# A change to a kernel

A Trainium2 kernel in raw Bass. Each change is traced through the code before it is run; then its result is given, and at the end why.

## The inputs

From the reference program:

~~~python
kernel_name = 'mk_adj_preln_d4_adj_r2_cad9c5'
~~~

The reference program's inputs, by name, type and shape:

~~~text
x: float32 [16, 512, 128]
adj: float32 [512, 512]
L0_gnn_W1: float32 [128, 128]
L0_gnn_b1: float32 [128]
L0_gnn_W2: float32 [128, 128]
L0_gnn_b2: float32 [128]
L1_gnn_Wg0: float32 [128, 128]
L1_gnn_bg0: float32 [128]
L1_gnn_Wg1: float32 [128, 128]
L1_gnn_bg1: float32 [128]
L1_gnn_Wih: float32 [4, 512, 128]
L1_gnn_Whh: float32 [4, 512, 128]
L1_gnn_bih: float32 [4, 512]
L1_gnn_bhh: float32 [4, 512]
L2_gnn_W1: float32 [256, 128]
L2_gnn_b1: float32 [256]
L2_gnn_g1: float32 [256]
L2_gnn_be1: float32 [256]
L2_gnn_W2: float32 [128, 256]
L2_gnn_b2: float32 [128]
L2_gnn_g2: float32 [128]
L2_gnn_be2: float32 [128]
L3_gnn_Wqkv: float32 [128, 384]
L3_gnn_Wo: float32 [128, 128]
~~~

## The kernel

This version passes the check below. Parts that the changes do not touch are left out, as marked.

~~~python
from contextlib import ExitStack, contextmanager
import concourse.bass as bass
from concourse import mybir
F32=mybir.dt.float32
ALU=mybir.AluOpType
ACT=mybir.ActivationFunctionType
AX=mybir.AxisListType
P=128
N=512
NT=N//P
class Steps:
    def __init__(self, sem, base=0):
        self.sem, self.base, self.n = sem, base, 0
# ... lines 14 to 20 left out
def constants(nc, sem, ident, ones, below, sub):
    filled=sem("filled"); shaped=sem("shaped")
    with nc.Block() as block:
        @block.gpsimd
        def _(pool):
# ... lines 26 to 29 left out
            nc.gpsimd.affine_select(out=below[:],in_=below[:],compare_op=ALU.is_gt,fill=0.0,base=-1,pattern=[[P,NT],[-1,N]],channel_multiplier=1).then_inc(shaped,1)
            nc.gpsimd.affine_select(out=sub[:],in_=sub[:],compare_op=ALU.is_equal,fill=0.0,base=-1,pattern=[[P,NT],[-1,N]],channel_multiplier=1).then_inc(shaped,1)
            pool.wait_ge(shaped,3)
def laplacian(nc, sem, psum, ident, adj_dram, adj, adjT, deg, L):
    with ExitStack() as c:
        sb1=lambda n,s: c.enter_context(nc.sbuf_tensor(n,s,F32))
# ... lines 36 to 38 left out
        with nc.Block() as block:
# ... lines 40 to 62 left out
            def _(v):
                k=Steps(step)
                def link(ins):
                    k.inc(ins); v.wait_ge(step,k.at())
# ... lines 67 to 74 left out
                link(nc.vector.tensor_tensor(st[:,3,:],st[:,8,:],st[:,2,:],ALU.subtract))
# ... lines 76 to 79 left out
                link(nc.vector.reciprocal(st[:,5,:],st[:,4,:]))
# ... lines 81 to 83 left out
                link(nc.vector.reciprocal(st[:,6,:],st[:,5,:]))
# ... lines 85 to 96 left out
                for t in range(NT):
                    k.inc(nc.vector.scalar_tensor_tensor(out=L[:,t,:],in0=tmp[:,t,:],scalar=st[:,7,t:t+1],in1=row[:],op0=ALU.mult,op1=ALU.mult))
                    k.inc(nc.vector.tensor_tensor(LT[:,t,:],tmp2[:,t,:],row[:],ALU.mult))
                v.wait_ge(step,k.at())
                for t in range(NT):
                    link(nc.vector.scalar_tensor_tensor(out=L[:,t,:],in0=LT[:,t,:],scalar=st[:,7,t:t+1],in1=L[:,t,:],op0=ALU.mult,op1=ALU.add))
                for t in range(NT):
                    link(nc.vector.tensor_scalar(L[:,t,:],L[:,t,:],0.5,None,ALU.mult))
                for t in range(NT):
                    link(nc.vector.tensor_tensor(L[:,t,t*P:(t+1)*P],L[:,t,t*P:(t+1)*P],ident[:],ALU.subtract))
DIS=6+NT+8
PANEL=8
DELTA=1e-12
TINY=1e-30
def panel_block(p): return PANEL*p//P
def panel_lag(p): return (5,4,4,3)[panel_block(p)]
def update_from(p): return (1,1,2,2)[panel_block(p)]
def version(m):
    v=0
    while PANEL*(v+1)+panel_lag(v)<=m: v+=1
    return v
def slot(m):
    return PANEL-1-m%PANEL if m//PANEL%2==0 else PANEL+m%PANEL
def pending(m):
    s=[slot(q) for q in range(max(1,PANEL*version(m)),m)]
    return (min(s),max(s)+1) if s else None
def copies_of(v):
    return sum(NT-panel_block(p) for p in range(v))
def update_tile(m):
    p=m//PANEL-1
    if p<0: return None
    t=panel_block(p)+m%PANEL-update_from(p)
    return (p,t) if m%PANEL>=update_from(p) and t<NT else None
def products(m):
    return sum(1 for q in range(1,m+1) if pe_tiles(q))
def pe_tiles(m):
    b=m//P
    if b==NT-1: return range(NT-1,NT)
    return range(b+1,NT) if b<2 and not update_tile(m) else range(0)
def tridiagonalise(nc, sem, psum, ident, ones, below, sub, A0, A1_, V, tau, esub):
    with ExitStack() as c:
# ... lines 138 to 149 stand in the diff
        by_kind=lambda a: a[:,G_:CW].rearrange("p (e s) -> p e s",s=SPREAD)
        halves=lambda a: a[:,1:1+2*SLOTS].rearrange("p (e s) -> p e s",s=SLOTS)
        def pair_dots(m): return halves(psum[6]) if m<SEP else halves(psum[0]) if m<TAIL else by_kind(psum[1])
# ... lines 153 to 159 stand in the diff
                pe.wait_ge(x_ready,1)
                for t in range(NT):
                    nc.tensor.matmul(MA[t][:],ident[:],A0[:,t,:],start=True,stop=True).then_inc(master,1)
                def transposed(p):
                    lo=G_+PANEL*(p%2)
                    for t in range(panel_block(p),NT):
                        ins=nc.tensor.transpose(GT[0:SPREAD+PANEL,t*P:(t+1)*P],XG[:,t,lo:lo+SPREAD+PANEL],ident[:])
                    ins.then_inc(gt_ps,1)
                def updated(p, t):
                    c0=PANEL*p
                    pe.wait_ge(gt_copied,3*p+3)
                    pe.wait_ge(A_copied,copies_of(p))
                    nc.tensor.matmul(MA[t][:,c0:N],gta[:,t*P:(t+1)*P],gtb[:,c0:N],start=False,stop=True,skip_group_check=True).then_inc(up_ps,1)
                def pivot(m): return ident[:,m%P:m%P+1].broadcast_to([P,P])
                def last_slot(m): return G_+SPREAD+pending(m)[1] if pending(m) else G_
                for m in range(1,N):
                    b=m//P; a=A[version(m)%2]; L=pending(m); tiles=pe_tiles(m)
                    def product():
                        if not tiles: return
                        pe.wait_ge(A_copied,copies_of(version(m)))
                        if b<NT-1 and m>PANEL: pe.wait_ge(gt_copied,3*((m-1)//PANEL))
                        for t in tiles:
                            ins=nc.tensor.matmul(ax(m),a[:,t,TAIL:N],XG[:,t,X_:X_+1],start=t==tiles[0],stop=t==NT-1)
                        ins.then_inc(Ax_ps,1)
                    pe.wait_ge(x_ready,m)
                    if b<NT-1:
                        for t in range(b,NT):
                            ins=nc.tensor.transpose(XR[:,t*P:(t+1)*P],XG[:,t,X_:X_+1].broadcast_to([P,P]),ident[:])
                        ins.then_inc(xrow_ps,1)
                        if m>=SEP:
                            pe.wait_ge(nrm_ready,m); pe.wait_ge(kap_ready,m-1)
                            nc.tensor.matmul(NG[:,0:1],ones[:],gp[:,0:1],start=True,stop=True).then_inc(s2_ps,1)
                        if m>1: pe.wait_ge(ub_ready,m-1); pe.wait_ge(w_ready,m-1)
                        nc.tensor.matmul(ROWS[:,X_:last_slot(m)],pivot(m),XG[:,b,X_:last_slot(m)],start=True,stop=True).then_inc(sel_ps,1)
                        if m<SEP:
                            pe.wait_ge(nrm_ready,m)
                            if m>1: pe.wait_ge(kap_ready,m-1); pe.wait_ge(gp_ready,m-1)
                            nc.tensor.matmul(NG,ones[:],gp[:],start=True,stop=True).then_inc(s2_ps,1)
                        else:
                            pe.wait_ge(gp_ready,m-1)
                            nc.tensor.matmul(pair_dots(m),ones[:],halves(gp),start=True,stop=True).then_inc(g_ps,1)
                        product()
                        if update_tile(m): updated(*update_tile(m))
                        pe.wait_ge(dp_ready,m)
                        nc.tensor.matmul(dots(m),ones[:],dp[:],start=True,stop=True).then_inc(dot_ps,1)
                    else:
                        xx=XG[:,NT-1,X_:X_+1].broadcast_to([P,P])
                        pe.wait_ge(e_ready,m-TAIL+1)
                        if m==TAIL: pe.wait_ge(kap_ready,m-1)
                        nc.tensor.matmul(NG[:,0:2],xx,XG[:,NT-1,E_:X_+1],start=True,stop=True).then_inc(s2_ps,1)
                        pe.wait_ge(ub_ready,m-1); pe.wait_ge(w_ready,m-1)
                        nc.tensor.matmul(pair_dots(m)[:,:,L[0]:L[1]],xx,by_kind(XG[:,NT-1,:])[:,:,L[0]:L[1]],start=True,stop=True).then_inc(g_ps,1)
                        product()
                        if update_tile(m): updated(*update_tile(m))
                        pe.wait_ge(y_ready,m)
                        nc.tensor.matmul(dots(m),V[:,NT-1,m-1:m].broadcast_to([P,P]),XG[:,NT-1,Y_:Y_+2],start=True,stop=True).then_inc(dot_ps,1)
                    if TAIL<=m+1<N:
                        pe.wait_ge(ub_ready,m); pe.wait_ge(pc_ready,m)
                        nc.tensor.matmul(ROWS[:,PC_:last_slot(m+1)],pivot(m+1),XG[:,NT-1,PC_:last_slot(m+1)],start=True,stop=True).then_inc(sel_ps,1)
                    if m>=PANEL and m%PANEL==0:
                        pe.wait_ge(ub_ready,m)
                        transposed(m//PANEL-1)
                p=PANELS-1
                pe.wait_ge(w_ready,LAST); pe.wait_ge(ub_ready,LAST)
                transposed(p)
                updated(p,NT-1)
                for t in range(NT):
                    pe.wait_ge(squares,t+1)
                    ins=nc.tensor.matmul(XR[:],ones[:],dsub[:,t,:],start=t==0,stop=t==NT-1)
                ins.then_inc(rest_ps,1)
            @block.scalar
            def _(act):
                def rows_copied(p):
                    c0=panel_block(p)*P
                    act.wait_ge(gt_ps,p+1)
                    nc.scalar.copy(gta[:,c0:N],GT[0:SPREAD+PANEL,c0:N]).then_inc(gt_copied,1)
                    for dst,src in ((0,SPREAD),(SPREAD,0)):
                        nc.scalar.activation(gtb[dst:dst+PANEL,c0:N],GT[src:src+PANEL,c0:N],ACT.Copy,scale=-1.0).then_inc(gt_copied,1)
                def tile_copied(p, t):
                    c0=PANEL*(p-p%2)
                    act.wait_ge(up_ps,copies_of(p)+(t-panel_block(p)+1))
                    nc.scalar.copy(A[(p+1)%2][:,t,c0:N],MA[t][:,c0:N]).then_inc(A_copied,1)
                for m in range(1,N):
                    i=m-1; b=m//P; sl=slice(b,NT); u=m%2; U_=G_+slot(m); wide=b<NT-1
                    new_rows=m>PANEL and m%PANEL==1
                    if wide:
                        act.wait_ge(x_ready,m)
                        nc.scalar.activation(sq[:,2,sl],XG[:,sl,X_],ACT.Square,accum_out=gp[:,0:1]).then_inc(nrm_ready,1)
                    if new_rows and m<SEP: rows_copied(m//PANEL-1)
# ... lines 249 to 259 stand in the diff
                    nc.scalar.activation(ubh[:,sl],XG[:,sl,U_],ACT.Copy,scale=-0.5).then_inc(ubh_ready,1)
                    nc.scalar.copy(tau[:,i:i+1],s[:,u,T0:T0+1]).then_inc(kept,1)
                    nc.scalar.copy(esub[:,i:i+1],s[:,u,S_:S_+1]).then_inc(kept,1)
                p=PANELS-1
                rows_copied(p); tile_copied(p,NT-1)
                act.wait_ge(A_copied,copies_of(PANELS)); act.wait_ge(kept,2*LAST)
            @block.vector
            def _(v):
                k=Steps(ds)
                def link(ins):
                    k.inc(ins); v.wait_ge(ds,k.at())
                k.inc(nc.vector.memset(XG[:],0.0)); k.inc(nc.vector.memset(tiny[:],TINY)); k.inc(nc.vector.memset(gp[:],0.0))
                k.inc(nc.vector.memset(gta[:],0.0)); k.inc(nc.vector.memset(gtb[:],0.0))
                for b_ in (V[:],tau[:,N-1:N],esub[:,N-1:N]): k.inc(nc.vector.memset(b_,0.0))
                link(nc.vector.tensor_scalar(dsub[:],sub[:],DELTA,None,ALU.mult))
# ... lines 275 to 303 stand in the diff
                    x,y,cc=XG[:,sl,X_],XG[:,sl,Y_],XG[:,sl,C_]
                    ALPHA=ROWS[:,X_:X_+1] if wide else NG[:,0:1]
                    S2=NG[:,0:1] if wide else NG[:,1:2]
                    n=L[1]-L[0] if L else 0
                    pairs=lambda: XG[:,sl,G_:CW].rearrange("p t (e s) -> p t e s",s=SPREAD)[:,:,:,L[0]:L[1]]
                    longs=[]
                    if wide:
                        longs=[(t,N) for t in range(b,NT-1)]
                        if not tiles: longs.append((NT-1,N))
                        elif tiles[0]*P>m: longs.append((NT-1,tiles[0]*P))
# ... lines 314 to 321 stand in the diff
                            mark("Ax",nc.vector.tensor_tensor_reduce(out=junk[:,t,m:hi],in0=XR[:,m:hi],in1=a[:,t,m:hi],scale=1.0,scalar=0.0,op0=ALU.mult,op1=ALU.add,accum_out=px[:,t:t+1]))
                    def inverse():
# ... lines 324 to 361 stand in the diff
                            after("Ax")
                            mark("Ax",nc.vector.tensor_tensor(px[:,NT-1:NT],px[:,NT-1:NT],ax(m),ALU.add))
                    def less(out, in0, t, q):
                        if L: return nc.vector.tensor_tensor(out,in0,cor[:,q,t],ALU.subtract)
                        return nc.vector.tensor_copy(out,in0)
                    def column_of_A():
# ... lines 368 to 428 stand in the diff
                    step(m)
                close(LAST)
                v.wait_ge(A_copied,copies_of(PANELS)); v.wait_ge(kept,2*LAST); v.wait_ge(ds,k.at())
                v.sem_clear(ds); k.n=0
                rest=junk[:,0]
                for t in range(NT):
                    link(nc.vector.tensor_tensor(dsub[:,t],below[:,t],V[:,t],ALU.mult))
                    nc.vector.tensor_tensor(dsub[:,t],dsub[:,t],dsub[:,t],ALU.mult).then_inc(squares,1)
                v.wait_ge(rest_ps,1)
                link(nc.vector.tensor_scalar(rest,XR[:],0.0,None,ALU.is_gt))
                link(nc.vector.tensor_tensor(tau[:],tau[:],rest,ALU.mult))
                link(nc.vector.tensor_scalar(rest,rest,2.0,-1.0,ALU.mult,ALU.add))
                link(nc.vector.tensor_tensor(esub[:],esub[:],rest,ALU.mult))
                link(nc.vector.tensor_tensor(esub[:,1:N],esub[:,1:N],rest[:,0:N-1],ALU.mult))
def diagonal_rows(nc, sem, psum, ident, A_cols, esub, d, e, neg_d, neg_e2, bound, k_index):
    with ExitStack() as c:
        sb1=lambda n,s: c.enter_context(nc.sbuf_tensor(n,s,F32))
        blk=sb1("diag_blk",[P,NT,P]); dc=sb1("d_col",[P,NT]); ab=sb1("abs_de",[P,2,N]); mx=sb1("max_de",[P,2]); ki=c.enter_context(nc.sbuf_tensor("k_int",[P,NT],mybir.dt.int32))
        step=sem("diag_step"); bc=sem("diag_bc"); io=sem("diag_iota")
        with nc.Block() as block:
            @block.gpsimd
            def _(pool):
                nc.gpsimd.iota(ki[:],[[P,NT]],base=0,channel_multiplier=1).then_inc(io,1)
            @block.tensor
            def _(pe):
                pe.wait_ge(step,NT+1)
                for t in range(NT):
                    ins=nc.tensor.matmul(psum[0][:,t*P:(t+1)*P],dc[:,t:t+1].broadcast_to([P,P]),ident[:],start=True,stop=True)
                ins.then_inc(bc,1)
# ... lines 458 to 460 left out
                def link(ins):
                    k.inc(ins); v.wait_ge(step,k.at())
# ... lines 463 to 490 left out
def eigenvalues(nc, sem, psum, ident, neg_d, neg_e2, bound, k_index, lam):
    with ExitStack() as c:
        sb1=lambda n,s: c.enter_context(nc.sbuf_tensor(n,s,F32))
# ... lines 494 to 496 left out
        tot=sb1("sturm_total",[P,6,GRID]); nb=sb1("n_below",[P,NT]); mark=sb1("pivots_mark",[P,2]); points_mark=sb1("points_mark",[P,2]); crow=sb1("count_rows",[P,P*GRID]); cmp=sb1("count_below",[P,P*GRID])
# ... lines 498 to 502 left out
        with nc.Block() as block:
# ... lines 504 to 530 left out
            def _(act):
                def sweep(s):
                    for h in range(HALVES):
                        act.wait_ge(ready,s*HALVES+(h+1))
                        if h>=2: act.wait_ge(counted,s*HALVES+(h-1))
                        nc.scalar.activation(flag[:,h%2],ring[:,h%2].rearrange("p a u k -> p (a u k)"),ACT.Sign,bias=pivot[:,0:1]).then_inc(flagged,1)
# ... lines 537 to 539 left out
            def _(v):
                k=Steps(step)
                def link(ins):
                    k.inc(ins); v.wait_ge(step,k.at())
                def counts(s):
# ... lines 545 to 548 left out
                    for h in range(HALVES):
                        v.wait_ge(xd_ready,s*HALVES+(h+1))
                        for u in range(UNROLL):
                            for op in range(2):
                                for dr in range(2):
# ... lines 554 to 556 left out
                                    R,S=rr[:,dr],ring[:,h%2,dr,slot,:]
# ... lines 558 to 563 left out
                                if h and u==0 and op==0: nc.vector.memset(mark[:],0.0).then_inc(ready,1)
                    v.wait_ge(swp,r.at())
                    nc.vector.memset(mark[:],0.0).then_inc(ready,1)
# ... lines 567 to 611 left out
def eigenvectors(nc, sem, psum, ident, d, e, lam, Z, Zt):
    with ExitStack() as c:
        sb1=lambda n,s: c.enter_context(nc.sbuf_tensor(n,s,F32))
# ... lines 615 to 618 left out
        c2=c.enter_context(ExitStack()); sb1=lambda n,s: c2.enter_context(nc.sbuf_tensor(n,s,F32))
# ... lines 620 to 639 left out
                def link(ins):
                    k.inc(ins); v.wait_ge(step,k.at())
# ... lines 642 to 694 left out
def vectors_from_factors(nc, sem, psum, ident, d, e, lam, fac, ek, Z, Zt):
    with ExitStack() as c:
        sb1=lambda n,s: c.enter_context(nc.sbuf_tensor(n,s,F32))
# ... lines 698 to 700 left out
        step=sem("vec2_step"); io=sem("vec2_iota"); bc=sem("lam_bc"); sq=sem("norm2_ready"); rt=sem("norm_root"); zt_ready=sem("zt_ready"); zp=sem("z_ps")
        sc=lambda j: s4[:,j,:]
        MN,MXP,NRM,Y,R,INV,ZL,RHO,VU,VAL,ACTV,REM,SGN,T0,T1=range(15)
        with nc.Block() as block:
# ... lines 705 to 718 left out
            def _(act):
                act.wait_ge(sq,1)
                nc.scalar.activation(sc(Y),sc(NRM),ACT.Sqrt).then_inc(rt,1)
# ... lines 722 to 726 left out
            def _(v):
                k=Steps(step)
                def link(ins):
                    k.inc(ins); v.wait_ge(step,k.at())
# ... lines 731 to 765 left out
                nc.vector.tensor_reduce(sc(NRM),g0[:],AX.X,ALU.add).then_inc(sq,1)
                v.wait_ge(sq,1); v.wait_ge(rt,1)
# ... lines 768 to 778 left out
                for l in range(1,LANES):
# ... lines 780 to 782 left out
                    below=lambda b: b[:,:,h-1:N:2*h]
# ... lines 784 to 813 left out
def back_transform(nc, sem, psum, ident, V, tau, U, UT):
    with ExitStack() as c:
        sb1=lambda n,s: c.enter_context(nc.sbuf_tensor(n,s,F32))
# ... lines 817 to 873 left out
                def link(ins):
                    k.inc(ins); v.wait_ge(dv,k.at())
# ... lines 876 to 910 left out
def symmetric_eigenvectors(nc, sem, psum, ident, ones, adj_dram, adj, adjT, deg, U, UT):
    with ExitStack() as c:
        def scope():
            stack=c.enter_context(ExitStack())
            return stack, lambda name,shape: stack.enter_context(nc.sbuf_tensor(name,shape,F32))
        _,sb=scope()
        A=UT; V=sb("V",[P,NT,N]); tau=sb("tau",[P,N]); d=sb("d",[P,N]); e=sb("e",[P,N+1]); lam=sb("lam",[P,NT])
# ... lines 918 to 920 left out
        below=sb("below",[P,NT,N]); sub=sb("sub",[P,NT,N])
        constants(nc,sem,ident,ones,below,sub)
        laplacian(nc,sem,psum,ident,adj_dram,adj,adjT,deg,A)
        tridiagonalise(nc,sem,psum,ident,ones,below,sub,A,U,V,tau,esub)
# ... lines 925 to 931 left out
        back_transform(nc,sem,psum,ident,V,tau,U,UT)
B=16
D=128
GROUP=4
# ... lines 936 to 939 left out
def load_parameters(nc, sem, psum, ident, prm, w):
    with ExitStack() as c:
        sb1=lambda n,s: c.enter_context(nc.sbuf_tensor(n,s,F32))
# ... lines 943 to 995 left out
ROWS={"L1_gnn_bih":(0,16),"L1_gnn_bhh":(16,16),"L0_gnn_b1":(32,1),"L2_gnn_b1":(33,2),"L2_gnn_g1":(35,2),"L2_gnn_be1":(37,2),"L2_gnn_b2":(39,1),"L2_gnn_g2":(40,1),"L2_gnn_be2":(41,1),"L1_gnn_bg0":(42,1)}
NROWS=43
NLOADS=NT+len(ROWS)+4+6+2
def layernorm_relu(nc, sem, tag, X, H):
    with ExitStack() as c:
        sb1=lambda n,s: c.enter_context(nc.sbuf_tensor(n+tag,s,F32))
        bs=sb1("ln_bn",[P,NT,B,6]); st=sb1("ln_stats",[P,8,NT,B])
        stats=sem("ln_stats"+tag); step=sem("ln_step"+tag); vr=sem("ln_var"+tag); rt=sem("ln_root"+tag); co=sem("ln_coef"+tag); ou=sem("ln_out"+tag); last=sem("ln_last"+tag)
        MEAN,DIF,VAR,Y,Q,RS,NB=range(7)
        ACT_T=NT-1
        with nc.Block() as block:
            @block.vector
            def _(v):
                k=Steps(step); n=Steps(stats)
                def link(ins):
                    k.inc(ins); v.wait_ge(step,k.at())
# ... lines 1012 to 1025 left out
                def coefficients(t):
# ... lines 1027 to 1033 left out
                    nc.vector.scalar_tensor_tensor(out=s(NB),in0=s(MEAN),scalar=-1.0,in1=s(RS),op0=ALU.mult,op1=ALU.mult).then_inc(co,1)
# ... lines 1035 to 1042 left out
                nc.vector.tensor_scalar(H[:,t],H[:,t],0.0,None,ALU.max).then_inc(last,1)
                v.wait_ge(last,1)
            @block.scalar
            def _(act):
                def root(t):
                    act.wait_ge(vr,t+1)
                    nc.scalar.activation(st[:,Y,t,:],st[:,VAR,t,:],ACT.Sqrt).then_inc(rt,1)
                def normalise(t, lo, hi):
                    act.wait_ge(co,t+1)
                    for b in range(lo,hi):
                        nc.scalar.activation(H[:,t,b,:],X[:,t,b,:],ACT.Relu,bias=st[:,NB,t,b:b+1],scale=st[:,RS,t,b:b+1]).then_inc(ou,1)
# ... lines 1054 to 1060 left out
def two_layers(nc, sem, tag, psum, H, M1, W1, b1, bias1, W2, b2row, M2, X=None, HT=None):
    with ExitStack() as c:
        sb1=lambda n,s: c.enter_context(nc.sbuf_tensor(n+tag,s,F32))
        hs=sb1("h_in",[P,2,NT,D]); ag=sb1("agg",[P,2,N]); hd=sb1("hid",[P,2,N]); hb=sb1("hid_raw",[P,2,N]); os=sb1("lin2",[P,NT,GROUP,D])
        names=("staged","agg_ps","agg_sb","hid_ps","hid_biased","hid_sb","out_ps","out_sb","y_ps","y_sb")
        S={n:sem(n+tag) for n in names}
        NG=B//GROUP
        AGG,HID,OUT,Y=psum[0:2],psum[2:4],psum[4:6],psum[6:8]
        with nc.Block() as block:
            @block.gpsimd
            def _(pool):
                with pool.Fori(0,NG) as g:
                    for u in range(GROUP):
                        if u>=2: pool.wait_ge(S["agg_ps"],g*GROUP+u-1)
                        else: pool.wait_ge(S["agg_ps"],g*GROUP)
                        nc.gpsimd.tensor_copy(hs[:,u%2],batch(H,g*GROUP+u)).then_inc(S["staged"],1)
# ... lines 1077 to 1112 left out
            def _(act):
                with act.Fori(0,NG) as g:
                    g4=g*GROUP
                    for s,u in order(2):
# ... lines 1117 to 1121 left out
                        else:
                            if u>=2: act.wait_ge(S["out_ps"],g4+(u-1))
                            else: act.wait_ge(S["out_ps"],g4)
                            if bias1 is None:
                                act.wait_ge(S["hid_ps"],g4+(u+1))
                                nc.scalar.activation(hd[:,u%2],HID[u%2][:],ACT.Relu,bias=b1).then_inc(S["hid_sb"],1)
# ... lines 1128 to 1130 left out
                    if HT is not None:
                        for j in range(NT):
                            act.wait_ge(S["y_ps"],g4+(j+1))
                            nc.scalar.activation(HT[:,bass.ds(g4+j,1),:].rearrange("p o n -> p (o n)"),Y[j%2][:],ACT.Relu).then_inc(S["y_sb"],1)
                if HT is not None: act.wait_ge(S["y_sb"],B)
            @block.vector
            def _(v):
                with v.Fori(0,NG) as g:
                    g4=g*GROUP
                    for s,u in order(2):
# ... lines 1141 to 1146 left out
                        else:
                            v.wait_ge(S["out_ps"],g4+(u+1))
                            if u==0: v.wait_ge(S["y_ps"],g4)
                            nc.vector.tensor_tensor(os[:,:,u,:],OUT[u%2][:].rearrange("p (t d) -> p t d",t=NT),b2row[:].unsqueeze(1).broadcast_to([P,NT,D]),ALU.add).then_inc(S["out_sb"],1)
                    if X is not None:
                        for j in range(NT):
                            v.wait_ge(S["y_ps"],g4+(j+1))
                            xs=X[:,j,bass.ds(g4,GROUP),:].rearrange("p u d -> p (u d)")
                            nc.vector.tensor_tensor(xs,xs,Y[j%2][:],ALU.add).then_inc(S["y_sb"],1)
                if X is not None: v.wait_ge(S["y_sb"],B)
def lstm_pass(nc, sem, psum, p, HT, WihT, WhhT, gate_bias):
# ... lines 1158 to 1171 left out
    with ExitStack() as c:
        sb1=lambda n,s: c.enter_context(nc.sbuf_tensor(n+tag,s,F32))
        gt=sb1("gates",[P,2,4,cols]); C=sb1("cell2",[P,2,cols]); th=sb1("tanh_c",[P,2,cols]); h2=sb1("state2",[P,2,cols]); fa=sb1("forget",[P,2,cols]); ia=sb1("input",[P,2,cols])
        gates_ps=sem("gates_ps"+tag); gates_sb=sem("gates_sb"+tag); cell=sem("cell"+tag); tc=sem("tanh_c"+tag); st=sem("state"+tag); outd=sem("window_out"+tag); loc=sem("lstm_step"+tag)
        I,F_,G,O=range(4)
        GATES=(I,G,F_,O)
        bank=lambda u,g: psum[4*u+g][:,0:cols]
        with nc.Block() as block:
# ... lines 1180 to 1198 left out
            def _(act):
                with act.Fori(0,chunks//2) as j:
                    base=j*(2*p)
                    def tail(s,u):
                        n=2*s+u
                        act.wait_ge(cell,base+(n+1))
                        nc.scalar.activation(th[:,u],C[:,u],ACT.Tanh,scale=0.5).then_inc(tc,1)
                        if s==p-1:
                            act.wait_ge(st,base+(n+1))
                            nc.scalar.activation(nodes(j*2+u,s),shaped(h2[:,u]),ACT.Copy,scale=0.5).then_inc(outd,1)
                    last=None
                    for s in range(p):
                        for u in range(2):
# ... lines 1212 to 1221 left out
                            last=(s,u)
# ... lines 1223 to 1225 left out
            def _(v):
                with v.Fori(0,chunks//2) as j:
# ... lines 1228 to 1234 left out
                    last=None
                    for s in range(p):
                        for u in range(2):
# ... lines 1238 to 1250 left out
                            last=(s,u)
                    tail(*last)
                v.wait_ge(st,chunks*p)
def add_transposed(nc, sem, tag, psum, ident, HT, X, scale=None, bias=None):
    with ExitStack() as c:
        sb1=lambda n,s: c.enter_context(nc.sbuf_tensor(n+tag,s,F32))
        q=sb1("ht_in",[P,2,N])
        stg=sem("ht_staged"+tag); tp=sem("ht_ps"+tag); ad=sem("ht_added"+tag)
        with nc.Block() as block:
            @block.scalar
            def _(act):
                with act.Fori(0,B//2) as j:
                    for u in range(2):
                        act.wait_ge(tp,j*2)
                        src=HT[:,bass.ds(j*2+u,1),:].rearrange("p o n -> p (o n)")
                        if scale is None: nc.scalar.copy(q[:,u],src).then_inc(stg,1)
                        else: nc.scalar.activation(q[:,u],src,ACT.Identity,bias=bias,scale=scale).then_inc(stg,1)
# ... lines 1268 to 1283 left out
def graph_matrices(nc, sem, psum, ident, adj, adjT, deg, bg0, AhT, bias1):
    with ExitStack() as c:
        sb1=lambda n,s: c.enter_context(nc.sbuf_tensor(n,s,F32))
# ... lines 1287 to 1305 left out
                def link(ins):
                    k.inc(ins); v.wait_ge(step,k.at())
# ... lines 1308 to 1326 left out
def batchnorm_layers(nc, sem, psum, ident, H, HQ, AhT, W1T, W2T, cols, X):
    with ExitStack() as c:
        sb1=lambda n,s: c.enter_context(nc.sbuf_tensor(n,s,F32))
        Pm=sb1("pre1",[P,2,B,N]); st1=sb1("bn_stats1",[P,2,B,6]); st2=sb1("bn_stats2",[P,B,6]); ag=sb1("bn_aggr",[P,3,2]); co=sb1("bn_coef",[P,8,3]); scl=sb1("bn_scale",[P,3]); bia=sb1("bn_bias",[P,3])
        def coefficients(tag, lo, hi, stats):
# ... lines 1332 to 1334 left out
            VAR,Y,R,Z,RS=(co[:,i,lo:hi] for i in range(5))
            with nc.Block() as block:
                @block.scalar
                def _(act):
                    act.wait_ge(vr,1)
                    nc.scalar.activation(Y,VAR,ACT.Sqrt).then_inc(rt,1)
# ... lines 1341 to 1343 left out
                    def link(ins):
                        k.inc(ins); v.wait_ge(step,k.at())
# ... lines 1346 to 1357 left out
        with ExitStack() as c2:
            hs=c2.enter_context(nc.sbuf_tensor("bn_h_in",[P,2,NT,D],F32)); a=c2.enter_context(nc.sbuf_tensor("bn_agg",[P,2,N],F32))
            stg=sem("bn1_staged"); aps=sem("bn1_agg_ps"); asb=sem("bn1_agg_sb"); pps=sem("bn1_ps"); psb=sem("bn1_sb"); sts=sem("bn1_stats")
            with nc.Block() as block:
                @block.gpsimd
                def _(pool):
                    with pool.Fori(0,B//2) as j:
                        for u in range(2):
                            pool.wait_ge(aps,j*2)
                            nc.gpsimd.tensor_copy(hs[:,u],batch(H,j*2+u)).then_inc(stg,1)
# ... lines 1368 to 1380 left out
                def _(act):
                    with act.Fori(0,B//2) as j:
# ... lines 1383 to 1385 left out
                        for u in range(2):
                            for f in range(2):
                                act.wait_ge(pps,j*4+(2*u+f+1))
                                nc.scalar.activation(Pm[:,f,bass.ds(j*2+u,1),:].rearrange("p o n -> p (o n)"),psum[2+2*u+f][:],ACT.Identity,bias=cols[:,33+f:34+f]).then_inc(psb,1)
                @block.vector
                def _(v):
                    with v.Fori(0,B//2) as j:
                        for u in range(2):
                            for f in range(2):
                                v.wait_ge(psb,j*4+(2*u+f+1))
                                nc.vector.bn_stats(st1[:,f,bass.ds(j*2+u,1),:].rearrange("p o n -> p (o n)"),Pm[:,f,bass.ds(j*2+u,1),:].rearrange("p o n -> p (o n)")).then_inc(sts,1)
                    v.wait_ge(sts,2*B)
        coefficients("1",0,2,[st1[:,0],st1[:,1]])
        with ExitStack() as c2:
            r=c2.enter_context(nc.sbuf_tensor("bn_relu",[P,2,2,N],F32))
            rel=sem("bn2_relu"); ops=sem("bn2_ps"); osb=sem("bn2_sb"); sts=sem("bn2_stats")
            with nc.Block() as block:
                @block.scalar
                def _(act):
                    with act.Fori(0,B//2) as j:
                        for u in range(2):
                            act.wait_ge(ops,j*2)
                            for f in range(2):
                                nc.scalar.activation(r[:,u,f],Pm[:,f,bass.ds(j*2+u,1),:].rearrange("p o n -> p (o n)"),ACT.Relu,bias=bia[:,f:f+1],scale=scl[:,f:f+1]).then_inc(rel,1)
# ... lines 1410 to 1418 left out
                def _(v):
                    with v.Fori(0,B//2) as j:
                        for u in range(2):
                            v.wait_ge(ops,j*2+(u+1))
                            nc.vector.tensor_scalar(HQ[:,bass.ds(j*2+u,1),:].rearrange("p o n -> p (o n)"),psum[u][:],cols[:,39:40],None,ALU.add).then_inc(osb,1)
                        for u in range(2):
                            v.wait_ge(osb,j*2+(u+1))
                            nc.vector.bn_stats(st2[:,bass.ds(j*2+u,1),:].rearrange("p o n -> p (o n)"),HQ[:,bass.ds(j*2+u,1),:].rearrange("p o n -> p (o n)")).then_inc(sts,1)
                    v.wait_ge(sts,B)
        coefficients("2",2,3,[st2[:]])
        add_transposed(nc,sem,"_bn",psum,ident,HQ,X,scale=scl[:,2:3],bias=bia[:,2:3])
def attention(nc, sem, psum, ident, adj, H, Wqkv, Wo, X, out):
    with ExitStack() as c:
        sb1=lambda n,s: c.enter_context(nc.sbuf_tensor(n,s,F32))
# ... lines 1433 to 1435 left out
        S={n:sem("att_"+n) for n in names}
# ... lines 1437 to 1439 left out
        with nc.Block() as block:
            @block.gpsimd
            def _(pool):
                nc.gpsimd.tensor_copy(am[:],adj[:]).then_inc(S["masked"],1)
                pool.wait_ge(S["masked"],1)
                nc.gpsimd.affine_select(out=am[:],in_=am[:],compare_op=ALU.is_ge,fill=-1e30,base=0,pattern=[[P,NT],[-1,N]],channel_multiplier=1).then_inc(S["masked"],1)
                with pool.Fori(0,B//2) as j:
                    for u in range(2):
                        pool.wait_ge(S["hT_ps"],j*2)
                        nc.gpsimd.tensor_copy(hs[:,u],batch(H,j*2+u)).then_inc(S["staged"],1)
# ... lines 1450 to 1496 left out
            def _(act):
# ... lines 1498 to 1505 left out
                def attend(b, u, more):
                    for t in range(NT):
                        act.wait_ge(S["neg_max"],b*NT+(t+1))
                        if t==0: act.wait_ge(S["pT_ps"],b*NT); act.wait_ge(S["inv"],b)
                        nc.scalar.activation(pr[:,t,0:w(t)],sc[:,t%2,0:w(t)],ACT.Exp,bias=st[:,0,t:t+1],accum_out=st[:,1,t:t+1]).then_inc(S["probs"],1)
# ... lines 1511 to 1525 left out
            def _(v):
# ... lines 1527 to 1529 left out
                def attend(b, u, more):
# ... lines 1531 to 1542 left out
                    nc.vector.reciprocal(st[:,2],st[:,1]).then_inc(S["inv"],1)
# ... lines 1544 to 1563 left out
    def sem(name):
        made.append(nc.alloc_semaphore(name=name)); return made[-1]
# ... lines 1566 to 1569 left out
def build(nc, args, out):
    with ExitStack() as c:
        sb=lambda n,s: c.enter_context(nc.sbuf_tensor(n,s,F32))
# ... lines 1573 to 1617 left out
~~~

## The check

Each version is built for the chip and then run in the instruction-level simulator with its race detector on. The run must end, and the outputs must be finite and agree with the reference within bounds. A version can fail by a data race, a semaphore race, a deadlock, NaN or inf, wrong values, a read of memory that it has not written, or a refusal by the build. The simulator fills memory that was never written with NaN and refuses most reads of bytes that still belong to an earlier tile.

## Change 1, to the kernel above

~~~diff
--- before.py
+++ after.py
@@ -138,12 +138,12 @@
         sb1=lambda n,s: c.enter_context(nc.sbuf_tensor(n,s,F32))
         SPREAD=32; E_,X_,Y_,C_,PC_,G_=range(6); CW=G_+2*SPREAD; SLOTS=2*PANEL
         XG=sb1("vectors",[P,NT,CW]); prod=sb1("pair_products",[P,NT,2,SLOTS]); gp=sb1("norm_and_pair_parts",[P,1+2*SLOTS]); cprod=sb1("correction_products",[P,2,NT,2*SLOTS]); cor=sb1("correction",[P,2,NT])
-        sq=sb1("small_products",[P,3,NT]); dp=sb1("dot_parts",[P,2]); px=sb1("A_x_col",[P,NT]); xym=sb1("x_y_below",[P,NT,2]); xt=sb1("x_scaled",[P,NT]); yq=sb1("y_scaled",[P,NT]); ubh=sb1("half_bu",[P,NT]); hs=sb1("sub_signed",[P,NT])
-        junk=sb1("products",[P,NT,N]); s=sb1("refl",[P,2,10]); tiny=sb1("tiny",[P,1]); dsub=sb1("delta_sub",[P,NT,N])
+        sq=sb1("small_products",[P,3,NT]); dp=sb1("dot_parts",[P,2]); px=sb1("A_x_col",[P,NT]); xm=sb1("x_below",[P,NT]); ym=sb1("y_below",[P,NT]); xq=sb1("x_by_shift",[P,NT]); xt=sb1("x_scaled",[P,NT]); yq=sb1("y_scaled",[P,NT]); ubh=sb1("half_bu",[P,NT])
+        junk=sb1("products",[P,NT,N]); s=sb1("refl",[P,2,11]); tiny=sb1("tiny",[P,1]); dsub=sb1("delta_sub",[P,NT,N])
         gta=sb1("pairs_rows",[SPREAD+PANEL,N]); gtb=sb1("pairs_rows_neg",[SPREAD+PANEL,N])
-        x_ready=sem("x_ready"); nrm_ready=sem("norm_part_ready"); gp_ready=sem("pair_parts_ready"); h_ready=sem("sign_ready"); u_ready=sem("beta_ready"); y_ready=sem("y_ready"); c_ready=sem("A_col_ready"); dp_ready=sem("dot_parts_ready"); kap_ready=sem("kappa_ready"); pc_ready=sem("p_col_ready"); w_ready=sem("w_ready"); ds=sem("dve_step"); e_ready=sem("unit_col_ready")
+        x_ready=sem("x_ready"); nrm_ready=sem("norm_part_ready"); gp_ready=sem("pair_parts_ready"); h_ready=sem("sign_ready"); xm_ready=sem("x_below_ready"); v_ready=sem("reflector_ready"); u_ready=sem("beta_ready"); y_ready=sem("y_ready"); c_ready=sem("A_col_ready"); dp_ready=sem("dot_parts_ready"); kap_ready=sem("kappa_ready"); pc_ready=sem("p_col_ready"); w_ready=sem("w_ready"); ds=sem("dve_step"); e_ready=sem("unit_col_ready")
         xrow_ps=sem("xrow_ps"); s2_ps=sem("s2_ps"); sel_ps=sem("rows_ps"); g_ps=sem("pair_dots_ps"); Ax_ps=sem("Ax_ps"); dot_ps=sem("u_dots_ps"); master=sem("A_in_psum"); gt_ps=sem("pairs_rows_ps"); up_ps=sem("A_updated_ps"); rest_ps=sem("rest_ps")
-        root=sem("root"); hs_ready=sem("sub_signed_ready"); ub_ready=sem("bu_ready"); ubh_ready=sem("half_bu_ready"); kept=sem("refl_kept"); gt_copied=sem("pairs_rows_copied"); A_copied=sem("A_copied"); squares=sem("rest_squares")
+        root=sem("root"); t2_ready=sem("twice_norm_ready"); s_ready=sem("shift_ready"); ub_ready=sem("bu_ready"); ubh_ready=sem("half_bu_ready"); kept=sem("refl_kept"); gt_copied=sem("pairs_rows_copied"); A_copied=sem("A_copied"); squares=sem("rest_squares")
         MA=psum[0:4]; XR,GT=psum[4:6]
         LAST=N-1; PANELS=N//PANEL; TAIL=(NT-1)*P; SEP=2*P
         NG=psum[6][:,0:1+2*SLOTS]; ROWS=psum[7][:,0:CW]
@@ -153,7 +153,7 @@
         def dots(m): return psum[6][:,2+2*SLOTS:4+2*SLOTS] if m<TAIL else psum[0][:,0:2]
         def ax(m): return psum[5][:,0:1] if m<TAIL else psum[0][:,2:3]
         A=(A0,A1_)
-        Y,R,H,T2,N2_,S_,T0,Q,KAP,KAPH=range(10)
+        Y,R,H,T2,N2_,S_,T0,Q,KAP,KAPH,QS=range(11)
         with nc.Block() as block:
             @block.tensor
             def _(pe):
@@ -249,11 +249,16 @@
                     act.wait_ge(s2_ps,m)
                     nc.scalar.activation(s[:,u,Y:Y+1],NG[:,0:1] if wide else NG[:,1:2],ACT.Sqrt,bias=tiny[:,0:1]).then_inc(root,1)
                     if TAIL<=m+1<N: nc.scalar.copy(XG[:,NT-1,E_:E_+1],ident[:,(m+1)%P:(m+1)%P+1]).then_inc(e_ready,1)
-                    if not wide:
-                        act.wait_ge(h_ready,m-TAIL+1)
-                        nc.scalar.activation(hs[:,sl],sub[:,sl,i],ACT.Copy,scale=s[:,u,H:H+1]).then_inc(hs_ready,1)
+                    if b==0:
+                        act.wait_ge(h_ready,m)
+                        nc.scalar.activation(s[:,u,T2:T2+1],NG[:,0:1],ACT.Identity,scale=s[:,u,R:R+1],bias=s[:,u,Y:Y+1]).then_inc(t2_ready,1)
+                        act.wait_ge(t2_ready,m)
+                        nc.scalar.activation(s[:,u,S_:S_+1],s[:,u,T2:T2+1],ACT.Copy,scale=s[:,u,H:H+1]).then_inc(s_ready,1)
                     if new_rows and m>=SEP: rows_copied(m//PANEL-1)
                     if update_tile(m): tile_copied(*update_tile(m))
+                    if not wide:
+                        act.wait_ge(y_ready,m)
+                        nc.scalar.activation(XG[:,sl,PC_],XG[:,sl,C_],ACT.Identity,scale=s[:,u,S_:S_+1],bias=XG[:,NT-1,Y_:Y_+1]).then_inc(pc_ready,1)
                     act.wait_ge(u_ready,m)
                     if wide: nc.scalar.activation(XG[:,sl,U_],V[:,sl,i],ACT.Copy,scale=s[:,u,T0:T0+1]).then_inc(ub_ready,1)
                     act.wait_ge(ub_ready,m)
@@ -275,29 +280,28 @@
                 link(nc.vector.tensor_tensor(xt[:],sub[:,:,0],below[:,:,0],ALU.add))
                 link(nc.vector.tensor_tensor(xt[:],A0[:,:,0],xt[:],ALU.mult))
                 nc.vector.tensor_tensor(XG[:,:,X_],xt[:],dsub[:,:,0],ALU.add).then_inc(x_ready,1)
+                v.wait_ge(x_ready,1)
+                link(nc.vector.tensor_tensor(xm[:],XG[:,:,X_],below[:,:,0],ALU.mult))
                 row_at=[0]
                 def close(q):
                     w=q%2; sl=slice(q//P,NT); early=TAIL<=q+1<N
                     col=lambda j: s[:,w,j:j+1]
-                    v.wait_ge(dot_ps,q)
+                    v.wait_ge(ubh_ready,q); v.wait_ge(pc_ready,q)
+                    if q>=PANEL and q%PANEL==0: v.wait_ge(gt_ps,q//PANEL)
+                    if q==LAST: v.wait_ge(dot_ps,q)
                     nc.vector.scalar_tensor_tensor(out=col(KAP),in0=col(S_),scalar=dots(q)[:,1:2],in1=dots(q)[:,0:1],op0=ALU.mult,op1=ALU.add).then_inc(kap_ready,1)
-                    if q<TAIL: p_col(q)
-                    v.wait_ge(ubh_ready,q)
-                    if q>=PANEL and q%PANEL==0: v.wait_ge(gt_ps,q//PANEL)
-                    v.wait_ge(pc_ready,q)
+                    if q<LAST:
+                        nb=slice((q+1)//P,NT)
+                        v.wait_ge(x_ready,q+1)
+                        nc.vector.tensor_tensor(xm[:,nb],XG[:,nb,X_],below[:,nb,q],ALU.mult).then_inc(xm_ready,1)
+                    v.wait_ge(kap_ready,q)
                     if early:
-                        v.wait_ge(kap_ready,q)
                         k.inc(nc.vector.tensor_scalar(col(KAPH),col(KAP),-0.5,None,ALU.mult)); half_at=k.at()
                         v.wait_ge(sel_ps,q+1)
-                    v.wait_ge(kap_ready,q)
                     nc.vector.scalar_tensor_tensor(out=XG[:,sl,G_+SPREAD+slot(q)],in0=ubh[:,sl],scalar=col(KAP),in1=XG[:,sl,PC_],op0=ALU.mult,op1=ALU.add).then_inc(w_ready,1)
                     if early:
                         v.wait_ge(ds,half_at)
                         k.inc(nc.vector.scalar_tensor_tensor(out=ROWS[:,G_+SPREAD+slot(q):G_+SPREAD+slot(q)+1],in0=col(KAPH),scalar=ROWS[:,G_+slot(q):G_+slot(q)+1],in1=ROWS[:,PC_:PC_+1],op0=ALU.mult,op1=ALU.add)); row_at[0]=k.at()
-                def p_col(q):
-                    sl=slice(q//P,NT)
-                    v.wait_ge(y_ready,q); v.wait_ge(c_ready,q)
-                    nc.vector.scalar_tensor_tensor(out=XG[:,sl,PC_],in0=XG[:,sl,C_],scalar=s[:,q%2,S_:S_+1],in1=XG[:,sl,Y_],op0=ALU.mult,op1=ALU.add).then_inc(pc_ready,1)
                 def step(m):
                     i=m-1; b=m//P; sl=slice(b,NT); NB=NT-b; u=m%2; a=A[version(m)%2]; L=pending(m); wide=b<NT-1; tiles=pe_tiles(m)
                     col=lambda j: s[:,u,j:j+1]
@@ -314,8 +318,8 @@
                     done={}
                     def mark(name, ins):
                         k.inc(ins); done[name]=k.at()
-                    def after(*names):
-                        v.wait_ge(ds,max(done[name] for name in names))
+                    def after(name):
+                        v.wait_ge(ds,done[name])
                     def multiply(count):
                         for _ in range(min(count,len(longs))):
                             t,hi=longs.pop(0)
@@ -324,38 +328,31 @@
                         v.wait_ge(root,m)
                         mark("R",nc.vector.reciprocal(col(R),col(Y)))
                     def sign():
-                        v.wait_ge(sel_ps,m)
-                        mark("H",nc.vector.tensor_scalar(col(H),ALPHA,0.0,0.5,ALU.is_ge,ALU.subtract))
-                    def signed_sub():
-                        after("H")
-                        mark("hs",nc.vector.tensor_scalar(hs[:,sl],sub[:,sl,i],col(H),None,ALU.mult))
+                        if wide: v.wait_ge(sel_ps,m)
+                        ins=nc.vector.tensor_scalar(col(H),ALPHA,0.0,0.5,ALU.is_ge,ALU.subtract)
+                        if b==0: ins.then_inc(h_ready,1)
+                        else: mark("H",ins)
                     def twice_norm():
                         after("R")
                         mark("T2",nc.vector.scalar_tensor_tensor(out=col(T2),in0=col(R),scalar=S2,in1=col(Y),op0=ALU.mult,op1=ALU.add))
                     def shift():
-                        after("T2","H")
+                        after("T2")
                         mark("S",nc.vector.tensor_tensor(col(S_),col(T2),col(H),ALU.mult))
                     def by_dots():
+                        if b==0: v.wait_ge(s_ready,m)
                         if not L: return
-                        if m<SEP: v.wait_ge(root,m)
-                        else: v.wait_ge(g_ps,m-SEP+1)
+                        if m>=SEP: v.wait_ge(g_ps,m-SEP+1)
                         mark("cy",nc.vector.tensor_tensor(cprod[:,0,sl,0:2*n].rearrange("p t (e s) -> p t e s",e=2),pairs(),pair_dots(m)[:,::-1,L[0]:L[1]].unsqueeze(1).broadcast_to([P,NB,2,n]),ALU.mult))
                     def by_rows():
                         if not L: return
-                        v.wait_ge(sel_ps,m)
                         mark("cc",nc.vector.tensor_tensor(cprod[:,1,sl,0:2*n].rearrange("p t (e s) -> p t e s",e=2),pairs(),by_kind(ROWS)[:,::-1,L[0]:L[1]].unsqueeze(1).broadcast_to([P,NB,2,n]),ALU.mult))
-                    def corrections():
+                    def corrections(last):
                         if not L: return
-                        after("cy","cc")
+                        after(last)
                         mark("cor",nc.vector.tensor_reduce(cor[:,:,sl],cprod[:,:,sl,0:2*n],AX.X,ALU.add))
                     def reflector():
-                        if b==0:
-                            after("S")
-                            mark("V",nc.vector.scalar_tensor_tensor(out=V[:,sl,i],in0=sub[:,sl,i],scalar=col(S_),in1=x,op0=ALU.mult,op1=ALU.add))
-                        else:
-                            if wide: after("T2","hs")
-                            else: v.wait_ge(hs_ready,m-TAIL+1); after("T2")
-                            mark("V",nc.vector.scalar_tensor_tensor(out=V[:,sl,i],in0=hs[:,sl],scalar=col(T2),in1=x,op0=ALU.mult,op1=ALU.add))
+                        if b>0: after("S")
+                        nc.vector.scalar_tensor_tensor(out=V[:,sl,i],in0=sub[:,sl,i],scalar=col(S_),in1=x,op0=ALU.mult,op1=ALU.add).then_inc(v_ready,1)
                     def add_product():
                         if tiles and wide and tiles[0]*P>m:
                             v.wait_ge(Ax_ps,products(m))
@@ -368,61 +365,64 @@
                         if L: after("cor")
                         less(cc,a[:,sl,m],sl,1).then_inc(c_ready,1)
                     def matrix_times_x():
-                        if wide: after(*(("Ax","cor") if L else ("Ax",)))
-                        else: v.wait_ge(Ax_ps,products(m)); after("cor")
+                        if wide: after("Ax")
+                        else: v.wait_ge(Ax_ps,products(m))
                         less(y,px[:,sl] if wide else ax(m),sl,0).then_inc(y_ready,1)
                     def dot_parts():
-                        v.wait_ge(y_ready,m); after("V")
+                        v.wait_ge(y_ready,m); v.wait_ge(v_ready,m)
                         k.inc(nc.vector.tensor_tensor_reduce(out=sq[:,0,sl],in0=V[:,sl,i],in1=y,scale=1.0,scalar=0.0,op0=ALU.mult,op1=ALU.add,accum_out=dp[:,0:1]))
-                        v.wait_ge(c_ready,m)
                         nc.vector.tensor_tensor_reduce(out=sq[:,1,sl],in0=V[:,sl,i],in1=cc,scale=1.0,scalar=0.0,op0=ALU.mult,op1=ALU.add,accum_out=dp[:,1:2]).then_inc(dp_ready,1)
                     def denominator():
-                        after("S")
+                        if b>0: after("S")
                         mark("N2",nc.vector.scalar_tensor_tensor(out=col(N2_),in0=col(S_),scalar=ALPHA,in1=col(S_),op0=ALU.add,op1=ALU.mult))
                     def inverses():
                         after("N2")
                         nc.vector.reciprocal(s[:,u,T0:T0+2],s[:,u,N2_:N2_+2]).then_inc(u_ready,1)
-                    def masked():
+                    def y_below():
                         v.wait_ge(y_ready,m)
-                        mark("xym",nc.vector.tensor_tensor(xym[:,sl],XG[:,sl,X_:Y_+1],below[:,sl,i].unsqueeze(2).broadcast_to([P,NB,2]),ALU.mult))
-                    def scaled():
-                        after("xym"); v.wait_ge(u_ready,m)
-                        mark("xt",nc.vector.tensor_scalar(xt[:,sl],xym[:,sl,0],col(T0),col(Q),ALU.mult,ALU.mult))
-                        mark("yq",nc.vector.scalar_tensor_tensor(out=yq[:,sl],in0=xym[:,sl,1],scalar=col(Q),in1=dsub[:,sl,m],op0=ALU.mult,op1=ALU.subtract))
+                        mark("ym",nc.vector.tensor_tensor(ym[:,sl],y,below[:,sl,i],ALU.mult))
+                    def x_by_shift(inverse_of_shift):
+                        if m>1: v.wait_ge(xm_ready,m-1)
+                        mark("xq",nc.vector.tensor_tensor(xq[:,sl],xm[:,sl],inverse_of_shift.broadcast_to([P,NB]),ALU.mult))
+                    def x_scaled():
+                        after("xq")
+                        mark("xt",nc.vector.tensor_tensor(xt[:,sl],xq[:,sl],col(T0).broadcast_to([P,NB]),ALU.mult))
+                    def y_scaled(inverse_of_shift):
+                        mark("yq",nc.vector.scalar_tensor_tensor(out=yq[:,sl],in0=ym[:,sl],scalar=inverse_of_shift,in1=dsub[:,sl,m],op0=ALU.mult,op1=ALU.subtract))
+                    def p_column():
+                        v.wait_ge(y_ready,m)
+                        nc.vector.scalar_tensor_tensor(out=XG[:,sl,PC_],in0=cc,scalar=col(S_),in1=y,op0=ALU.mult,op1=ALU.add).then_inc(pc_ready,1)
                     if m>1: close(m-1)
                     if wide:
                         if L:
-                            v.wait_ge(ub_ready,m-1); v.wait_ge(x_ready,m); v.wait_ge(w_ready,m-1)
+                            v.wait_ge(ub_ready,m-1); v.wait_ge(w_ready,m-1)
                             link(nc.vector.tensor_tensor(prod[:,sl,:,0:n],pairs(),x.unsqueeze(2).unsqueeze(3).broadcast_to([P,NB,2,n]),ALU.mult))
                             nc.vector.tensor_reduce(halves(gp)[:,:,L[0]:L[1]],prod[:,sl,:,0:n].rearrange("p t e s -> p e s t"),AX.X,ALU.add).then_inc(gp_ready,1)
                         v.wait_ge(A_copied,copies_of(version(m))); v.wait_ge(xrow_ps,m)
                         if b==0:
-                            multiply(2); inverse(); sign(); multiply(1); twice_norm(); multiply(2)
-                            by_dots(); by_rows(); shift(); add_product(); corrections(); reflector()
-                            matrix_times_x(); column_of_A()
+                            multiply(2); inverse(); after("R"); sign(); multiply(3)
+                            by_dots(); by_rows(); add_product(); corrections("cc"); reflector()
+                            column_of_A(); matrix_times_x(); denominator()
                         elif b==1:
-                            multiply(3); sign(); inverse(); signed_sub(); by_dots(); twice_norm(); by_rows()
-                            add_product(); corrections(); reflector()
-                            matrix_times_x(); column_of_A(); shift()
+                            multiply(3); sign(); by_rows(); inverse(); by_dots(); twice_norm()
+                            corrections("cy"); shift(); add_product(); column_of_A(); reflector(); matrix_times_x(); denominator()
                         else:
-                            multiply(2); inverse(); sign(); twice_norm(); signed_sub(); by_rows(); by_dots()
-                            reflector(); corrections(); shift()
-                            matrix_times_x(); column_of_A()
-                        dot_parts(); denominator(); masked(); inverses(); scaled()
+                            multiply(2); inverse(); sign(); twice_norm(); by_rows(); shift(); by_dots()
+                            reflector(); corrections("cy"); denominator(); column_of_A(); matrix_times_x()
+                        dot_parts(); inverses(); y_below(); p_column()
+                        after("ym")
+                        x_by_shift(col(Q)); y_scaled(col(Q)); x_scaled(); last="xt"
                     else:
-                        v.wait_ge(ub_ready,m-1); v.wait_ge(w_ready,m-1); v.wait_ge(ds,row_at[0])
-                        by_rows(); inverse()
-                        nc.vector.tensor_scalar(col(H),ALPHA,0.0,0.5,ALU.is_ge,ALU.subtract).then_inc(h_ready,1)
-                        by_dots(); twice_norm(); corrections()
-                        v.wait_ge(h_ready,m-TAIL+1); after("T2")
-                        mark("S",nc.vector.tensor_tensor(col(S_),col(T2),col(H),ALU.mult))
-                        reflector(); column_of_A(); matrix_times_x()
-                        denominator(); masked(); inverses(); p_col(m)
-                        v.wait_ge(u_ready,m); after("V")
+                        v.wait_ge(ds,row_at[0])
+                        by_rows(); inverse(); sign(); twice_norm(); by_dots(); corrections("cy"); shift()
+                        reflector(); column_of_A(); matrix_times_x(); denominator()
+                        mark("Qs",nc.vector.reciprocal(col(QS),col(S_))); y_below(); inverses()
+                        after("ym"); x_by_shift(col(QS))
+                        v.wait_ge(u_ready,m)
                         nc.vector.tensor_scalar(XG[:,sl,G_+slot(m)],V[:,sl,i],col(T0),None,ALU.mult).then_inc(ub_ready,1)
-                        scaled()
+                        x_scaled(); y_scaled(col(QS)); last="yq"
                     if m<LAST:
-                        after("yq"); v.wait_ge(dot_ps,m)
+                        v.wait_ge(dot_ps,m); after(last)
                         nc.vector.scalar_tensor_tensor(out=XG[:,sl,X_],in0=xt[:,sl],scalar=dots(m)[:,0:1],in1=yq[:,sl],op0=ALU.mult,op1=ALU.subtract).then_inc(x_ready,1)
                 for m in range(1,N):
                     if m%64==0: v.wait_ge(ds,k.at()); v.sem_clear(ds); k.n=0
~~~

### Trace

1. Hunks in order.
 - Buffers and semaphores: `xym`, `hs`, `hs_ready` go. `xm`, `ym`, `xq`, `xm_ready`, `v_ready`, `t2_ready`, `s_ready` come. `s` widens from 10 to 11 columns, with `QS`=10.
 - Scalar: for b==0 it computes T2 and S_. In the tail (m>=384) it computes column PC_ and increments `pc_ready`.
 - Vector prologue: one `xm` product.
 - `close`: waits reordered, `xm` added, `p_col` dropped.
 - Helpers: `after` takes one name, and several waits are dropped.
 - Step body: reordered for b==0, 1, 2 and the tail.

2. Names. Every body line of `tridiagonalise` is printed or in the diff, and no use of `hs`, `xym`, `signed_sub`, `masked`, `scaled` or `p_col` survives. Every remaining `after(...)` passes one string. Free-size change: `xym` 32 B and `hs` 16 B leave, three 16 B buffers and 8 B of `s` come, so +8 B before any padding. Three more semaphores net, against the 256 on the core, of which some are reserved; the live total cannot be formed from the printed lines.

3. Ordering rule needed below. The Trainium skill's PSUM page gives VectorE and ScalarE queues as strict FIFO and says an increment attached to an engine instruction fires on its completion. The Vector page warns that FIFO alone does not make a same-engine read safe, so a semaphore wait or an explicit drain must lie between. The code's counter waits such as `after("R")`, with later `ds` increments possibly outstanding, only make sense if one engine completes in order. So a wait on a later Vector instruction covers earlier ones, but some wait or explicit drain must exist for each read.

4. Scalar path for b==0, m=1. Vector: `inverse()` waits root 1 and writes R; `after("R")`; `sign()` waits `sel_ps` 1 and increments `h_ready` to 1. Scalar waits `h_ready` 1, so H and R are complete, and its own Y was already read by Vector after root. T2 = NG·R+Y, wait `t2_ready` 1, S_ = T2·H, `s_ready` 1. Vector's `by_dots` waits `s_ready` before its `if not L: return`, so m=1 is covered too. At m=127 all three counts are 127, and none increments later. Operands: a PSUM input with [P,1] SBUF scale and bias is legal on ScalarE.

5. Could Scalar's NG read collide in psum[6]? Vector's next psum[6] read is `pair_dots`, behind `s_ready`. Tensor's next write there is `dots(m)`, behind `dp_ready`, which follows `reflector`. Vector's kap read of `dots(m-1)` precedes `kap_ready`, and the NG matmul of m waits for that (m>1). Bank 6 is serialized.

6. Does waiting `h_ready` before `tile_copied` make a cycle for b==0? Lag is 5. For p=0, tiles are copied at m=9..12, while version 1 is needed at m=13. Vector at m therefore waits only for copies from earlier Scalar trips. `rows_copied` stays before root. No cycle.

7. Dropped waits in `by_dots`/`by_rows`. m<SEP means b is 0 or 1, and `inverse()` with its root wait precedes `by_dots` in both. `by_rows` follows `sign()`, which waits `sel_ps`, for b=0,1,2. In the tail `close(m-1)` is early and waits `sel_ps` m. `corrections` names the later product each time: "cc" for b==0, "cy" elsewhere.

8. `matrix_times_x` no longer waits for "cor". `column_of_A` precedes it in all four orders and has `if L: after("cor")`. `dot_parts` lost `c_ready`, but cc is now issued before y and y_ready m is waited; in-order completion covers cc. `shift` waits T2 only: H is marked before T2 in b==1, b==2 and the tail.

9. Multiplications. For b==0 there are at most four `longs` against 2+3; b==1 has 3 against 3; b==2 has 2 against 2. None is lost.

10. `close(q)`. For q<511, `dot_ps` q was waited at the end of step q, and q==LAST has its own wait. The `pc_ready`, `ubh_ready` and `gt_ps` waits now stand before kap. At q=8, Tensor reaches `transposed(0)` after `ub_ready` 8, with no need of kap 8. Scalar reaches ubh after `u_ready`. Neither waits for `close(q)`, so no deadlock.

11. `xm`: prologue column 0 is linked. `close(q)` waits `x_ready` q+1, multiplies by `below[:,nb,q]` and increments `xm_ready` to q; step m waits m-1, and i=m-1=q agrees with the old mask. At m=128 nb is already slice(1,4), equal to sl. For m=511, `close(510)` supplies it.

12. Q in the wide path: `inverses` writes T0 and Q with `u_ready`, not waited by Vector now. `y_below` is issued after it and `after("ym")` is waited before `x_by_shift(col(Q))`; in-order completion covers Q and T0. `x_scaled` waits "xq". The last wait "xt" follows yq. In the tail, "Qs" precedes "ym", `u_ready` is waited before T0 is used, and "yq" follows xt. V for the tail's ub is issued before the reciprocal behind `u_ready`.

13. PC_ in the tail. Scalar at m=384 waits `y_ready` 384. S_, C_ and Y_ precede that on Vector. Is old PC_ still being read? `close(383)` read it for w, and waited `sel_ps` 384, which covers Tensor's ROWS matmul; both precede y 384. `close(m)` waits `pc_ready` m before C_ and Y_ are rewritten.

14. `pc_ready` now has two producers. Vector's 383rd increment is waited by `close(383)` before y 384, which gates Scalar's 384th. Tensor's wait for 383 is behind `sel_ps` 384, waited likewise. The counts are ordered.

15. Tail entry: only `ds` at `row_at[0]` remains. That ROWS write is issued after w, so w is complete. `ub_ready` m-1 is implied by `ubh_ready` in `close`. `ds` is cleared at m=384 before step 384, whose `close(383)` then sets `row_at`, so the value is not stale. NG is covered by root through `inverse()`, ahead of `sign()`. A's version for `column_of_A`: the tail tile is copied at m%8==2, and root of m%8==3 follows it on Scalar.

16. Psum[0] in the tail: kap reads `dots(q)` there, and Tensor's `product()` at q+1 writes it after `w_ready` q, issued after kap. Psum[7]: the ROWS matmul at the end of m=383 waits `pc_ready` 383, issued after `denominator` read ALPHA.

17. Arithmetic: V = x+S·sub equals the old T2·H·sub form; xt = x·below/(S·N2); yq = y·below/S−δ; all as before up to rounding.

18. Nothing found fails. The riskiest new access is Scalar's PC_ column in the tail, closed by `act.wait_ge(y_ready,m)` together with Vector's `sel_ps` wait in `close`. A remaining risk is whether same-engine completion order is credited in steps 8 and 12. The forecast is a pass.

Verdict before the run: it passes the check (chance of passing: 82 in 100).

### Result

The version passed the check.

## Why change 1 passed

A near version failed with a data race:

~~~text
RaceCondition: Single-core race (core 0)
READ(y_below) without proper synchronization with prior op WRITE(y_below) which is DVE instruction #89, but this READ is only synchronized with DVE instructions through #88.
Prior Instruction I-14594 : DVE TensorTensor wait:S[y_ready]>=1 out=[dt.float32@y_below_set:[[4, 128], [1, 4]]] in=[dt.float32@vectors_set+2:[[276, 128], [69, 4]], dt.float32@below_set:[[2048, 128], [512, 4]]] op=AluOpType.mult  update:S[dve_step]++1
[cut]
~~~

From that version to this one:

~~~diff
--- before.py
+++ after.py
@@ -411,5 +411,5 @@
                             reflector(); corrections("cy"); denominator(); column_of_A(); matrix_times_x()
                         dot_parts(); inverses(); y_below(); p_column()
-                        v.wait_ge(u_ready,m)
+                        after("ym")
                         x_by_shift(col(Q)); y_scaled(col(Q)); x_scaled(); last="xt"
                     else:
~~~

The most fragile place is the wide path, which no longer has a Vector wait on `u_ready`. `y_below` is issued after `inverses()`, then `y_scaled(col(Q))` reads `ym`, and `x_by_shift` and `x_scaled` read Q and T0. One line, `after("ym")`, protects all of them. It waits for the `ym` product itself, and the reciprocal that writes T0 and Q was issued earlier on the same queue.

The near version had `v.wait_ge(u_ready,m)` there. The reciprocal raises `u_ready`, and it stands before `y_below`, so the wait says nothing about `ym`. The message shows this: the product into `y_below` is DVE #89, and the read is synchronized only through #88. #88 is likely that reciprocal; the message does not name it.

The deciding rule has two sources. The Vector skill page says that queue order does not make a same-engine read safe. The words "only synchronized with DVE instructions through #88" show the checker crediting a wait with Vector instructions up to a point, so a wait on a later instruction covers earlier ones.

Elsewhere, `act.wait_ge(y_ready,m)` orders Scalar's PC_ column in the tail, and `h_ready`, `t2_ready` and `s_ready` order its T2 and S_ in block 0.

The trace in hindsight. Step 12 decided it: it names `after("ym")` and derives that it covers `ym`, Q and T0. Step 13 closes the moved PC_ write.

One detail is false for one panel, p=47; for p from 48 to 62 it holds. Step 15 says "the tail tile is copied at m%8==2". For p=47, `panel_block` is 2 and `update_from` is 2, so `update_tile(386)` gives t=2 and `update_tile(387)` gives t=3, the tail tile. That copy falls at m%8==3. Version 48 is first read at m=388 (8*48+4), whose root follows on Scalar, so the conclusion stands.

The doubt left in step 18, whether same-engine completion order is credited, is settled for the simulator by the pass and by the message's wording. Nothing here was run on a chip.

To carry over. When a same-engine wait is swapped for a semaphore raised by another instruction, check that this instruction is issued no earlier than the writer of every operand read next. Here a wait on the last-issued writer covered the earlier ones, and a wait on an earlier one left `ym` open.
